# A change to a kernel

A Trainium2 kernel in raw Bass. Each change is traced through the code before it is run; then its result is given, and at the end why.

## The inputs

From the reference program:

~~~python
kernel_name = 'mk_adaln_attn_ffn_d2_seqx_r8_2a09cc'
~~~

The reference program's inputs, by name, type and shape:

~~~text
x: float32 [32, 32, 256]
itok_B_1_198: int32 [32]
itok_B_0_7: int32 [32]
cond_1: float32 [32, 1]
itok_Bx257_0_4111: int32 [32, 257]
itok_B_37_3939: int32 [32]
L0_cond_weights: float32 [200, 32, 32]
L0_attn_ln_g: float32 [256]
L0_attn_ln_b: float32 [256]
L0_attn_Wq: float32 [256, 256]
L0_attn_bq: float32 [256]
L0_attn_Wk: float32 [256, 256]
L0_attn_bk: float32 [256]
L0_attn_Wv: float32 [256, 256]
L0_attn_bv: float32 [256]
L0_attn_Wo: float32 [256, 256]
L0_attn_bo: float32 [256]
L0_cond2_Wg: float32 [256, 1024]
L0_cond2_Wu: float32 [256, 1024]
L0_cond2_Wd: float32 [1024, 256]
L0_cond2_Ag: float32 [8, 256, 16]
L0_cond2_Bg: float32 [8, 16, 1024]
L0_cond2_Au: float32 [8, 256, 16]
L0_cond2_Bu: float32 [8, 16, 1024]
L0_cond2_Ad: float32 [8, 1024, 16]
L0_cond2_Bd: float32 [8, 16, 256]
L0_ffn_w_gate: float32 [1024, 256]
L0_ffn_w_up: float32 [1024, 256]
L0_ffn_w_down: float32 [256, 1024]
L1_cond_Wq: float32 [256, 256]
L1_cond_Wk: float32 [256, 256]
L1_cond_Wv: float32 [256, 256]
L1_cond_Wo: float32 [256, 256]
L1_attn_Wq: float32 [256, 256]
L1_attn_Wk: float32 [256, 256]
L1_attn_Wv: float32 [256, 256]
L1_attn_Wo: float32 [256, 256]
L1_attn_bank_weights: float32 [16, 4]
L1_attn_memories: float32 [4, 16, 16, 16]
L1_attn_memory_norms: float32 [4, 16, 16]
L1_cond2_Wq: float32 [256, 256]
L1_cond2_Wk: float32 [128, 256]
L1_cond2_Wv: float32 [128, 256]
L1_cond2_Wo: float32 [256, 256]
L1_cond2_q_norm_scale: float32 [32]
L1_cond2_k_norm_scale: float32 [32]
L1_cond2_k_blocks: float32 [4112, 4, 16, 32]
L1_cond2_v_blocks: float32 [4112, 4, 16, 32]
L1_ffn_Wr: float32 [16, 256]
L1_ffn_bias: float32 [16]
L1_ffn_Wg: float32 [16, 256, 128]
L1_ffn_Wu: float32 [16, 256, 128]
L1_ffn_Wd: float32 [16, 128, 256]
L1_ffn_sWg: float32 [256, 128]
L1_ffn_sWu: float32 [256, 128]
L1_ffn_sWd: float32 [128, 256]
~~~

## The kernel

This version passes the check below. Parts that the changes do not touch are left out, as marked.

~~~python
import itertools
from contextlib import ExitStack
import numpy as np
import concourse.bass as bass
from concourse import mybir
F32 = mybir.dt.float32
F32R = mybir.dt.float32r
I32 = mybir.dt.int32
U32 = mybir.dt.uint32
ALU = mybir.AluOpType
ACT = mybir.ActivationFunctionType
AXX = mybir.AxisListType.X
# ... lines 13 to 16 left out
NT = T // P
# ... lines 18 to 82 left out
def layout(i):
# ... lines 84 to 87 left out
    f["mix_table"] = i["L0_cond_weights"].reshape(-1, 32)
# ... lines 89 to 161 left out
def program(nc, small_at, x_tok_d, x_feat_d, mix_table, small_d, ints_d, wA_d, wB_d, wF_d, wG_d, wL_d, wP_d,
# ... lines 163 to 167 left out
    with ExitStack() as ctx:
        sems = {}
        def sem(name):
            if name not in sems:
                sems[name] = ctx.enter_context(nc.semaphore(name))
            return sems[name]
# ... lines 174 to 208 left out
        mix_w = cut(work, 12288, 256).rearrange("p (g f) -> p g f", g=NT)
# ... lines 210 to 220 left out
        mix_rows = int_buf(NT)
# ... lines 222 to 262 left out
        class Attention:
# ... lines 264 to 273 left out
            def wait(self, engine, name, count):
                engine.wait_ge(self.s(name), count + (0 if self.biased else ATT_TOTAL[name]))
# ... lines 276 to 561 left out
        class Gated:
# ... lines 563 to 589 left out
            def count(self, name, n):
                for layer in self.earlier:
                    n += (4 if name in ("out", "x_hi", "x_lo") else
                          layer.n_splits if name in ("gu_hi", "gu_lo", "dn_hi", "dn_lo") else
                          0 if name in ("z_done", "z_ready", "z_hi", "z_lo", "zd_ready", "sum_done") else layer.n_units)
                return n
            def wait(self, engine, name, n):
                engine.wait_ge(self.s(name), self.count(name, n))
# ... lines 598 to 1413 left out
        def page_scalar(act):
# ... lines 1415 to 1491 left out
            for b in range(B):
# ... lines 1493 to 1502 left out
                if b == 24:
                    act.wait_ge(sem("route_logit"), 5)
                    nc.scalar.activation(logit[:, PART[0]], ps[:, LOGIT_BANK, D:D + 5 * NE].rearrange("p (g e) -> p g e", e=NE), ACT.Copy)\
# ... lines 1506 to 1527 left out
        def after(n, t=work, top=[r0 + 704]):
# ... lines 1529 to 1531 left out
        PART = (slice(0, 5), slice(5, NT))
        part_len = [s.stop - s.start for s in PART]
        own = after(2 * part_len[0] * NE).rearrange("p (c g e) -> p c g e", c=2, e=NE)
        before = after(P)
# ... lines 1536 to 1541 left out
        rows_of = [rows_both[:, c] for c in range(2)]
# ... lines 1543 to 1595 left out
        def route_half(dve, h):
            tt, ts, stt = nc.vector.tensor_tensor, nc.vector.tensor_scalar, nc.vector.scalar_tensor_tensor
            reduce = nc.vector.tensor_reduce
            g, n_part = PART[h], part_len[h]
# ... lines 1600 to 1729 left out
                yield
            else:
                done(tt(second_delta, ahead[1], known, ALU.subtract))
                settled()
                done(tt(later, later, over_experts(second_delta), ALU.mult))
                settled()
                done(tt(place[:, g], place[:, g], later, ALU.add))
            settled()
            done(tt(own[:, :, 0:n_part], place[:, g].unsqueeze(1).to_broadcast([P, 2, n_part, NE]), pick[:, :, g], ALU.mult))
            yield
            settled()
            done(reduce(placef[:, :, g], own[:, :, 0:n_part], AXX, ALU.add))
            yield
            settled()
            nc.vector.tensor_copy(placei[:, :, g], placef[:, :, g]).then_inc(sem("route_place"), 1)
            state["route_step"] = step[0]
        def first_columns(dve):
            for c in range(2):
                nc.vector.tensor_copy(rows_of[c][:, :, D + 1].bitcast(I32), token_id[:, c * NT:(c + 1) * NT])\
                    .then_inc(sem("route_step1"), 1)
            for c in range(2):
                nc.vector.tensor_tensor(rows_of[c][:, PART[0], D], rst[:, PART[0], c], rst[:, PART[0], 4], ALU.mult)\
                    .then_inc(sem("route_step1"), 1)
        def route_vector(dve):
            for _ in state["first_half"]:
                pass
            for _ in route_half(dve, 1):
                pass
        def over_vector(dve):
            tt, ts = nc.vector.tensor_tensor, nc.vector.tensor_scalar
            step = [state["route_step"]]
            def link(ins):
                ins.then_inc(sem("route_step1"), 1)
                step[0] += 1
                dve.wait_ge(sem("route_step1"), step[0])
            by_tile = lambda a: a.unsqueeze(1).to_broadcast([P, NOVER, NE])
            number = ebase[:, 0:NOVER].unsqueeze(2).to_broadcast([P, NOVER, NE])
            link(tt(tiles[1], tiles[1], tiles[0], ALU.subtract))
            link(nc.vector.scalar_tensor_tensor(ahead[1], ahead[1], upto[0][:, NE - 1:NE], ahead[0], ALU.add, ALU.subtract))
            link(nc.vector.scalar_tensor_tensor(upto[1], tiles[1], float(P), ahead[1], ALU.mult, ALU.add))
            yield
            link(tt(over_oh, by_tile(ahead[0]), number, ALU.is_le))
            yield
            for edge, sign in ((upto[0], ALU.subtract), (ahead[1], ALU.add), (upto[1], ALU.subtract)):
                link(tt(over_b, by_tile(edge), number, ALU.is_le))
                link(tt(over_oh, over_oh, over_b, sign))
                yield
            link(tt(over_t, over_oh, by_tile(const("e16")), ALU.mult))
            yield
            link(nc.vector.tensor_reduce(jw, over_t, AXX, ALU.add))
            link(ts(jw, jw, float(P), const("slot_at"), ALU.mult, ALU.add))
            nc.vector.tensor_copy(over_w, jw).then_inc(sem("route_place"), 1)
        PIECES = (slice(0, 1), slice(1, 6), slice(6, NE), slice(NE, N_TILE))
        def tile_x(t):
            return x_tile[:, t, :]
        def tile_w(t):
            return w_low[:, t, :] if t < LOW else w_high[:, t - LOW, :] if t < NE else w_over[t - NE]
        def experts_tensor(pe):
            def turn(t):
                pe.wait_ge(sem(f"x_read{sum(t >= piece.start for piece in PIECES) - 1}"), 16)
                if t >= 2:
                    pe.wait_ge(sem("tile_x"), t - 1)
                for k in range(KC):
                    tr = nc.tensor.transpose(ps[:, 6 + t % 2, k * P:(k + 1) * P], tile_x(t)[:, k * P:(k + 1) * P], ident)
                tr.then_inc(sem("tile_turned"), 1)
            def gate_up(t):
                pe.wait_ge(sem("tile_x"), t + 1)
                if t >= NE:
                    pe.wait_ge(sem(f"w_over{(t - NE) % 3}"), 16 * ((t - NE) // 3 + 1))
                if t >= 2:
                    pe.wait_ge(sem("tile_h"), t - 1)
                for m in range(2):
                    for k in range(KC):
                        mm = nc.tensor.matmul(ps[:, t % 2, m * P:(m + 1) * P], tile_w(t)[:, (2 * m + k) * P:(2 * m + k + 1) * P],
                                              x_turned[:, t % 2, k * P:(k + 1) * P], start=(k == 0), stop=(k == KC - 1))
                mm.then_inc(sem("tile_gu"), 1)
            def down(t):
                pe.wait_ge(sem("tile_h"), t + 1)
                if t >= 2:
                    pe.wait_ge(sem("tile_y"), t - 1)
# ... lines 1810 to 1820 stand in the diff
                    down(t - 2)
            for q in range(4):
                pe.wait_ge(sem("chosen_sum"), q + 1)
                for k in range(KC):
                    for g in (2 * q, 2 * q + 1):
                        tr = nc.tensor.transpose(ps[:, 2 * q + k, (g % 2) * P:(g % 2 + 1) * P], chosen[:, g, 0, k * P:(k + 1) * P],
                                                 ident)
                tr.then_inc(sem("chosen_turned"), 1)
        def experts_vector(dve):
            def keep_x(t):
                dve.wait_ge(sem("tile_turned"), t + 1)
                if t >= 2:
                    dve.wait_ge(sem("tile_gu"), t - 1)
                nc.vector.tensor_copy(x_turned[:, t % 2, :], ps[:, 6 + t % 2, 0:D]).then_inc(sem("tile_x"), 1)
            def hidden(t):
                dve.wait_ge(sem("tile_act"), t + 1)
                if t >= 2:
                    dve.wait_ge(sem("tile_down"), t - 1)
                nc.vector.tensor_tensor(unit_h[:, t % 2, :], ps[:, t % 2, P:2 * P], unit[:, t % 2, :], ALU.mult)\
                    .then_inc(sem("tile_h"), 1)
            for t in range(N_TILE + 1):
                if t < N_TILE:
                    keep_x(t)
                if t >= 1:
                    hidden(t - 1)
            for q in range(5):
                if q < 4:
                    g = slice(2 * q, 2 * q + 2)
                    dve.wait_ge(sem(f"chosen{q}"), 16)
                    nc.vector.tensor_tensor(chosen[:, g, 0], chosen[:, g, 0], chosen[:, g, 1], ALU.add).then_inc(sem("chosen_sum"), 1)
                if q >= 1:
                    h = q - 1
                    dve.wait_ge(sem("chosen_turned"), h + 1)
                    to = xT[:, :, h * D:(h + 1) * D]
                    nc.vector.tensor_tensor(to, ps[:, 2 * h:2 * h + 2, 0:D], to, ALU.add).then_inc(sem("ffn_out"), 1)
        def experts_scalar(act):
            for t in range(N_TILE + 1):
                if t < N_TILE:
                    act.wait_ge(sem("tile_gu"), t + 1)
                    if t >= 2:
                        act.wait_ge(sem("tile_h"), t - 1)
                    nc.scalar.activation(unit[:, t % 2, :], ps[:, t % 2, 0:P], ACT.Silu).then_inc(sem("tile_act"), 1)
                if t >= 1:
                    u = t - 1
                    act.wait_ge(sem("tile_down"), u + 1)
                    if u == 0:
                        act.wait_ge(sem("sent"), 16 * 2 * NT)
                    if u >= 8 and u % 4 == 0:
                        act.wait_ge(sem(f"y_sent{u // 4 % 2}"), 64 * (u // 8))
                    nc.scalar.activation(y_tile[:, u % 8, :], ps[:, 4 + u % 2, 0:D], ACT.Copy, scale=tile_x(u)[:, D:D + 1])\
                        .then_inc(sem("tile_y"), 1)
        def send_half(pool, h):
            if h == 0:
                pool.wait_ge(sem("sorted_blank"), 16)
                pool.wait_ge(sem("route_step1"), 4)
            pool.wait_ge(sem("route_place"), h + 1)
            for b in range(PART[h].start // 2, (PART[h].stop + 1) // 2):
                for c in range(2):
                    pool.wait_ge(sem("rows_kept"), 2 * b + c + 1)
                    for g in range(max(2 * b, PART[h].start), min(2 * b + 2, PART[h].stop)):
                        nc.gpsimd.indirect_dma_start(
                            sorted_d, bass.IndirectOffsetOnAxis(ap=placei[:, c, g:g + 1].bitcast(U32), axis=0),
                            rows_of[c][:, g, :], None).then_inc(sem("sent"), 16)
        def experts_gpsimd(pool):
            send = nc.gpsimd.indirect_dma_start
            by = lambda rows: bass.IndirectOffsetOnAxis(ap=rows.bitcast(U32), axis=0)
            for t in range(N_TILE):
                pool.wait_ge(sem("tile_y"), t + 1)
                send(chosen_d, by(tile_x(t)[:, D + 1:ROW]), y_tile[:, t % 8, :], None, bounds_check=2 * T - 1, oob_is_err=False)\
                    .then_inc(sem(f"y_sent{t // 4 % 2}"), 16)
        def route_exponents(act, h):
            g = PART[h]
            act.wait_ge(sem(f"route_step{h}"), ROUTE_SHIFTED[h])
            nc.scalar.activation(prb[:, g], prb[:, g], ACT.Exp).then_inc(sem("route_exp"), 1)
            nc.scalar.activation(rst[:, g, 0:2], rst[:, g, 0:2], ACT.Exp).then_inc(sem("route_exp"), 1)
        def keep_rows(act, b):
            act.wait_ge(sem("rows_made"), b + 1)
            for c in range(2):
                nc.scalar.activation(rows_of[c][:, 2 * b:2 * b + 2, 0:D],
                                     ps[:, ROW_BANK[b], :].rearrange("p (g f) -> p g f", g=2), ACT.Copy)\
                    .then_inc(sem("rows_kept"), 1)
        def route_scalar(act):
            keep_rows(act, 1)
            route_exponents(act, 1)
            keep_rows(act, 2)
            keep_rows(act, 3)
        att_a = Attention(xnT, 0, ("mix_out", 0), ("ld_wA", 16), True, xT)
        att_b = Attention(xT, 2048, ("ffn_out", 4), ("ld_late", 48), False, None)
        att_b.first_wait = fold_query
        att_b.beside_tensor = lambda pe, c: lin_query(pe, 0, c)
        att_b.beside_vector = lin_first_vector
        att_b.beside_scalar = lin_first_scalar
        def weights(base, *shapes):
            got = []
            for k, n in shapes:
                got.append(cut(wbig, base, k * n).rearrange("p (k n) -> p k n", k=k))
                base += k * n
            return got
        ag, au, wguA, wdA, bd = weights(0, (KC, P), (KC, P), (2 * KC + 2, HID), (HID // P, D + P), (1, D))
        wguB, wdB = weights(wF_d.shape[1], (2 * KC, HID), (HID // P, D))
        shared = w_high[:, NE - LOW, :]
        wguE, wdE = [shared[:, a:a + n * w].rearrange("p (k n) -> p k n", k=n) for a, n, w in ((0, 2 * KC, P), (2 * D, 1, D))]
        lora = {"first": [ag, au], "down_second": bd[:, 0, :]}
        state = {}
        def prep_vector(first):
            def run(dve, i):
                if "prep" not in state:
                    state["prep"] = prep_run(dve)
                state["prep"](PREP[first + i])
            return run
        def prep_tensor(pe, i):
            if i != SPREAD_UNIT:
                return
            pe.wait_ge(sem("prep_step"), N_SPREAD)
            nc.tensor.transpose(ps[:, 3, 0:B], krow[:, 0:P], ident[0:B, 0:B])
            nc.tensor.matmul(ps[:, 3, B:NGT], last32.rearrange("p q j -> p (q j)"), row("seqdiv"), start=True, stop=True)
            nc.tensor.matmul(ps[:, 3, 64:64 + 3 * B * NWR], row("ones"), spread.rearrange("p k b s -> p (k b s)"),
                             start=True, stop=True).then_inc(sem("prep_spread"), 1)
        def angles_scalar(act, i):
            if i != 15:
                return
            act.wait_ge(sem("prep_step"), N_PREP)
            nc.scalar.activation(sinb.rearrange("p g f -> p (g f)"), ang[:, :], ACT.Sin).then_inc(sem("rope_ready"), 1)
            nc.scalar.activation(cosb.rearrange("p g f -> p (g f)"), angc[:, :], ACT.Sin).then_inc(sem("rope_ready"), 1)
            lin_coef_scalar(act)
        def gather(dst, table, rows, bound=None):
            return nc.gpsimd.indirect_dma_start(
                dst, None, table, bass.IndirectOffsetOnAxis(ap=rows.bitcast(U32), axis=0),
                **({} if bound is None else {"bounds_check": bound, "oob_is_err": False}))
        def cached_rows(pool, i):
            if i == 0:
                pool.wait_ge(sem("ffn_z_done"), 4)
                pool.wait_ge(sem("prep_step"), N_SPREAD + 3)
            for t in range(i * B // UNITS, (i + 1) * B // UNITS):
                gather(kv[:, t, :], cache, key_rowi[:, t:t + 1]).then_inc(sem("cached"), 16)
        ffn_a = Gated([], xT, wguA, wdA, HID // P, ("att_out", 0), "ld_wF", ("att_pv_done", NT), ("att_pv_done", NT),
                      lora=lora, out_to=yT, extra_tensor=prep_tensor, extra_vector=prep_vector(0))
        ffn_b = Gated([ffn_a], yT, wguB, wdB, HID // P, ("ffn_out", 0), "ld_wG", ("ffn_up_done", 15), ("ffn_down_done", 15),
                      add=True, out_to=xT, extra_vector=prep_vector(UNITS), extra_scalar=angles_scalar, extra_gpsimd=cached_rows)
        ffn_a.following, ffn_b.early = ffn_b, 1
        moe = Gated([ffn_a, ffn_b], None, None, wdE, 1, None, "ld_wE", None, None)
        SHARED_BANK, SUM_BANK = ((7, LOGIT_BANK), (3, 2)), ((0, 1), (4, 5))
        def shared_tensor(pe):
            gu = shared_gu.rearrange("p (k m j) -> p k m j", k=KC, m=2)
            def gate_up(n):
                for m in range(2):
                    if SHARED_BANK[n][m] == LOGIT_BANK:
                        pe.wait_ge(sem("route_step1"), ROUTE_BIASED[1])
                    if SHARED_BANK[n][m] == 2:
                        pe.wait_ge(sem("route_place"), 2)
                    for k in range(KC):
                        mm = nc.tensor.matmul(ps[:, SHARED_BANK[n][m], :], gu[:, k, m, :], oT[:, k, n * HALF:(n + 1) * HALF],
                                              start=(k == 0), stop=(k == KC - 1))
                    mm.then_inc(sem("ffn_gate_done" if m == 0 else "ffn_up_done"), 1)
            def down(n):
                moe.wait(pe, "h_ready", n + 1)
                for oc in range(KC):
# ... lines 1978 to 1987 stand in the diff
            next(over)
            next(over)
            for n in range(2):
                moe.wait(dve, "up_done", n + 1)
                moe.wait(dve, "act_ready", n + 1)
                nc.vector.tensor_tensor(hid[:, n, :], ps[:, SHARED_BANK[n][1], :], gated[:, n, :], ALU.mult)\
                    .then_inc(sem("ffn_h_ready"), 1)
                next(over)
                next(over)
            for n in range(2):
                moe.wait(dve, "down_done", n + 1)
                for oc in range(KC):
                    to = xT[:, oc, n * HALF:(n + 1) * HALF]
                    nc.vector.tensor_tensor(to, ps[:, SUM_BANK[n][oc], :], to, ALU.add).then_inc(sem("ffn_out"), 1)
            for _ in over:
                pass
        def shared_scalar(act):
            for n in range(2):
                moe.wait(act, "gate_done", n + 1)
                nc.scalar.activation(gated[:, n, :], ps[:, SHARED_BANK[n][0], :], ACT.Silu).then_inc(sem("ffn_act_ready"), 1)
        block = ctx.enter_context(nc.Block())
        @block.sync
        def _(sp):
            sp.dma_start(ints[:, :], ints_d).then_inc(sem("ld_ints"), 16)
            sp.dma_start(x_tok.rearrange("p g f -> p (g f)"), x_tok_d).then_inc(sem("ld_x_tok"), 16)
            sp.dma_start(small[:, 0:n_early], small_d[:, 0:n_early]).then_inc(sem("ld_early"), 16)
            for pair in range(NT // 2):
                sp.wait_ge(sem(f"mix_gather{pair}"), 32)
                if pair == 1:
                    sp.dma_start(wmid[:, 0:2048], wA_d).then_inc(sem("ld_wA"), 16)
            sp.dma_start(small[:, n_early:], small_d[:, n_early:]).then_inc(sem("ld_small"), 16)
            sp.dma_start(xT.rearrange("p c t -> p (c t)"), x_feat_d).then_inc(sem("ld_x_feat"), 16)
            n = wF_d.shape[1]
            pieces = 3
            cuts = [n * i // pieces for i in range(pieces + 1)]
            for i in range(pieces):
                sp.wait_ge(sem("att_scores_done"), i + 1)
                sp.dma_start(wbig[:, cuts[i]:cuts[i + 1]], wF_d[:, cuts[i]:cuts[i + 1]]).then_inc(sem("ld_wF"), 16)
            sp.wait_ge(sem("att_scores_done"), 4)
            sp.dma_start(wbig[:, n:n + wG_d.shape[1]], wG_d).then_inc(sem("ld_wG"), 16)
            sp.dma_start(wmid[:, 2048:4096], wB_d).then_inc(sem("ld_late"), 16)
            sp.dma_start(wmid[:, 4096:4096 + wL_d.shape[1]], wL_d).then_inc(sem("ld_late"), 16)
            sp.dma_start(wrt[:, :], wR_d).then_inc(sem("ld_late"), 16)
            sp.wait_ge(sem("att_out"), ATT_TOTAL["out"])
            sp.dma_start(sorted_d.rearrange("(t p) f -> p t f", p=P),
                         blank.unsqueeze(1).to_broadcast([P, N_TILE, ROW])).then_inc(sem("sorted_blank"), 16)
            sp.wait_ge(sem("ffn_out"), 8)
            sp.dma_start(wpage, wP_d).then_inc(sem("ld_wP"), 16)
            sp.dma_start(shared_gu, wE_d[NE * P:(NE + 1) * P, 0:2 * D]).then_inc(sem("ld_wP"), 16)
            for n in range(2):
                sp.wait_ge(sem("page_rot"), n + 1)
                sp.wait_ge(sem("page_v_raw"), n + 1)
                sp.dma_start(new_kv[n * HALF:(n + 1) * HALF, :].rearrange("(g p) f -> p g f", p=P),
                             newkv[:, 4 * n:4 * n + 4, :]).then_inc(sem("page_new"), 16)
            sp.wait_ge(sem("lin_scaled"), 16)
            sp.wait_ge(sem("lin_mem"), 4)
            sp.wait_ge(sem("overlay2"), 16 * 10)
            sp.wait_ge(sem("overlay3"), 16 * 10)
            by_expert = wE_d.rearrange("(e p) f -> p e f", p=P)
            sp.dma_start(w_high, by_expert[:, LOW:NE + 1, :]).then_inc(sem("ld_wE"), 16)
            sp.dma_start(w_low, by_expert[:, 0:LOW, :]).then_inc(sem("ld_wE_low"), 16)
            sp.wait_ge(sem("sent"), 16 * 2 * NT)
            sp.wait_ge(sem("page_pv"), B // 4)
            for n, t in enumerate(PIECES):
                sp.dma_start(x_tile[:, t, :], sorted_d.rearrange("(t p) f -> p t f", p=P)[:, t, :]).then_inc(sem(f"x_read{n}"), 16)
            sp.wait_ge(sem("route_place"), 3)
            sp.wait_ge(sem("ffn_out"), moe.count("out", 4))
            for j in range(NOVER):
                if j >= 3:
                    sp.wait_ge(sem(f"w_over{j % 3}"), 16 * (j // 3))
                row = nc.sync.value_load(over_w[0:1, j:j + 1], min_val=0, max_val=NE * P)
                sp.dma_start(w_over[j], wE_d[bass.ds(row, P), :]).then_inc(sem(f"w_over{j % 3}"), 16)
            sp.wait_ge(sem("y_sent0"), 16 * 16)
            sp.wait_ge(sem("y_sent1"), 16 * 15)
            for q in range(4):
                sp.dma_start(chosen[:, 2 * q:2 * q + 2].rearrange("p g c f -> p g (c f)"),
                             chosen_d.rearrange("(g p c) f -> p g (c f)", c=2, p=P)[:, 2 * q:2 * q + 2])\
                    .then_inc(sem(f"chosen{q}"), 16)
            for q in range(4):
                sp.wait_ge(sem("ffn_out"), moe.count("out", 4 + q + 1))
                sp.dma_start(out.rearrange("(c p) t -> p c t", p=P)[:, :, q * D:(q + 1) * D],
                             xT[:, :, q * D:(q + 1) * D]).then_inc(sem("stored"), 16)
            sp.wait_ge(sem("stored"), 64)
        @block.gpsimd
        def _(pool):
            pool.wait_ge(sem("mix_rows"), 1)
            for g in range(NT):
                gather(mix_w[:, g, :], mix_table, mix_rows[:, g:g + 1]).then_inc(sem(f"mix_gather{g // 2}"), 16)
            att_a.gpsimd(pool)
            ffn_a.gpsimd(pool)
            ffn_b.gpsimd(pool)
            pool.wait_ge(sem("ffn_down_done"), ffn_b.count("down_done", 16))
            nc.gpsimd.memset(vpar.rearrange("p g a h d -> p (g a h d)"), 0.0).then_inc(sem("zeroed"), 1)
            nc.gpsimd.memset(pdiag.rearrange("p r h q -> p (r h q)"), 0.0).then_inc(sem("zeroed"), 1)
            pool.wait_ge(sem("cached"), 16 * B)
            att_b.gpsimd(pool)
            pool.wait_ge(sem("att_pv_done"), 2 * NT)
            nc.gpsimd.tensor_tensor(token_low, const("token").unsqueeze(1).to_broadcast([P, 3, P]),
                                    const("quad")[:, 0:3].unsqueeze(2).to_broadcast([P, 3, P]), ALU.mult)\
                .then_inc(sem("page_token"), 1)
            nc.gpsimd.tensor_tensor(token_high, const("token"), const("quad")[:, 3:4].to_broadcast([P, P]), ALU.mult)\
                .then_inc(sem("page_token"), 1)
            pool.wait_ge(sem("prep_step"), N_PREP)
            order = [t for q4 in range(B // 4) for t in [B + q4] + list(range(4 * q4, 4 * q4 + 4))]
            pool.wait_ge(sem("page_new"), 32)
            pool.wait_ge(sem("page_rot"), 2)
            for n, t in enumerate(order):
                q4 = n // 5
                if q4 >= 4 and n % 5 == 0:
                    pool.wait_ge(sem(f"overlay{q4 % 4}"), 16 * 5)
                gather(kv[:, t, :], new_kv, new_rowi[:, t:t + 1], T - 1).then_inc(sem(f"overlay{q4 % 4}"), 16)
            send_half(pool, 0)
            send_half(pool, 1)
            experts_gpsimd(pool)
        @block.scalar
        def _(act):
            act.wait_ge(sem("masks"), 1)
            z = zeros.unsqueeze(1).to_broadcast([P, 8, 512])
            nc.scalar.activation(vpar.rearrange("p g a h d -> p g (a h d)"), z, ACT.Copy).then_inc(sem("zeroed"), 1)
            nc.scalar.activation(pdiag.rearrange("p r h q -> p (r h q)").rearrange("p (k x) -> p k x", k=8), z, ACT.Copy)\
                .then_inc(sem("zeroed"), 1)
            for h in range(2):
                act.wait_ge(sem("mix_var"), h + 1)
                nc.scalar.activation(rstd[:, 4 * h:4 * h + 4], rstd[:, 4 * h:4 * h + 4], ACT.Sqrt)\
                    .then_inc(sem("mix_sqrt"), 1)
            att_a.scalar(act)
            ffn_a.scalar(act)
            ffn_b.scalar(act)
            act.wait_ge(sem("ffn_down_done"), ffn_b.count("down_done", 16))
            att_b.scalar(act)
            lin_scalar(act)
            page_scalar(act)
            route_scalar(act)
            shared_scalar(act)
            experts_scalar(act)
        @block.vector
        def _(dve):
            nc.vector.memset(zeros, 0.0).then_inc(sem("masks"), 1)
            dve.wait_ge(sem("ld_ints"), 16)
            nc.vector.scalar_tensor_tensor(mix_rows, ints[:, 0:NT], 32.0, ints[:, ints_d.shape[1] - NT:ints_d.shape[1]],
                                           ALU.mult, ALU.add).then_inc(sem("mix_rows"), 1)
            dve.wait_ge(sem("ld_early"), 16)
            nc.vector.tensor_scalar(admask[:, :], ints[:, 2 * NT:2 * NT + B], const("adapter"), None, ALU.is_equal)\
                .then_inc(sem("masks"), 1)
            nc.vector.memset(blank[:, 0:D + 1], 0.0).then_inc(sem("masks"), 1)
            nc.vector.tensor_copy(blank[:, D + 1:ROW].bitcast(I32), no_token).then_inc(sem("masks"), 1)
            nc.vector.tensor_scalar(temps[:, :], const("temp"), 4.0, 0.25, ALU.min, ALU.mult).then_inc(sem("masks"), 1)
            def mix_moments(pair):
                dve.wait_ge(sem("mixed"), 2 * pair + 2)
                for g in (2 * pair, 2 * pair + 1):
                    nc.vector.bn_stats(stats[:, g, :], ps[:, pair, (g % 2) * D:(g % 2 + 1) * D]).then_inc(sem("mix_moments"), 1)
                for g in (2 * pair, 2 * pair + 1):
                    dve.wait_ge(sem("mix_moments"), 4 * pair + g % 2 + 1)
                    nc.vector.bn_aggr(meanvar[:, g, :], stats[:, g, :]).then_inc(sem("mix_moments"), 1)
            def mix_normalize(h):
                q = slice(4 * h, 4 * h + 4)
                dve.wait_ge(sem("mix_moments"), 8 * h + 8)
                nc.vector.tensor_scalar(rstd[:, q], meanvar[:, q, 1], 1e-5, None, ALU.add).then_inc(sem("mix_var"), 1)
                dve.wait_ge(sem("mix_sqrt"), h + 1)
                nc.vector.reciprocal(rstd[:, q], rstd[:, q]).then_inc(sem("mix_rstd"), 1)
                dve.wait_ge(sem("mix_rstd"), h + 1)
                for g in range(4 * h, 4 * h + 4):
                    nc.vector.tensor_scalar(xn_tok[:, g, :], ps[:, g // 2, (g % 2) * D:(g % 2 + 1) * D],
                                            meanvar[:, g, 0:1], rstd[:, g:g + 1], ALU.subtract, ALU.mult)\
                        .then_inc(sem("mix_norm"), 1)
            def mix_affine(h):
                for c in range(KC):
                    dve.wait_ge(sem("mix_turned"), 2 * h + c + 1)
                    nc.vector.tensor_scalar(xnT[:, c, h * HALF:(h + 1) * HALF], ps[:, 4 + 2 * c + h, :],
                                            const("ln_g")[:, c:c + 1], const("ln_b")[:, c:c + 1], ALU.mult, ALU.add)\
                        .then_inc(sem("mix_out"), 1)
            mix_moments(0)
            mix_moments(1)
            mix_normalize(0)
            mix_moments(2)
            mix_affine(0)
            mix_moments(3)
            mix_normalize(1)
            mix_affine(1)
            att_a.vector(dve)
            dve.wait_ge(sem("masks"), 5)
            ffn_a.vector(dve)
            ffn_b.vector(dve)
            lin_coef(dve)
            keep_fold(dve)
            att_b.vector(dve)
            lin_vector(dve)
            page_vector(dve)
            route_vector(dve)
            shared_vector(dve)
            experts_vector(dve)
        @block.tensor
        def _(pe):
            pe.wait_ge(sem("ld_x_tok"), 16)
            def mix(g):
                pe.wait_ge(sem(f"mix_gather{g // 2}"), 32)
                for j in range(4):
                    q = slice(32 * j, 32 * j + 32)
                    mm = nc.tensor.matmul(ps[q, g // 2, (g % 2) * D:(g % 2 + 1) * D], mix_w[q, g, :], x_tok[q, g, :],
                                          start=True, stop=True)
                mm.then_inc(sem("mixed"), 1)
            def mix_turn(h):
                for c in range(KC):
                    for g in range(4 * h, 4 * h + 4):
                        pe.wait_ge(sem("mix_norm"), g + 1)
                        tr = nc.tensor.transpose(ps[:, 4 + 2 * c + h, (g % 4) * P:(g % 4 + 1) * P],
                                                 xn_tok[:, g, c * P:(c + 1) * P], ident)
                    tr.then_inc(sem("mix_turned"), 1)
            for g in range(6):
                mix(g)
            pe.wait_ge(sem("ld_early"), 16)
            mix_turn(0)
            mix(6)
            mix(7)
            att_a.second_input = lambda: mix_turn(1)
            att_a.tensor(pe)
            ffn_a.tensor(pe)
            ffn_b.tensor(pe)
            att_b.tensor(pe)
            lin_tensor(pe)
            page_tensor(pe)
            route_tensor(pe)
            shared_tensor(pe)
            experts_tensor(pe)
def kernel(**inputs):
    import concourse.bacc as _bacc
    from concourse.bass_utils import run_bass_kernel_spmd as _run
    nc = _bacc.Bacc("TRN2", target_bir_lowering=False, num_devices=1)
    arrays, args = {}, []
    packed, small_at = layout({k: np.asarray(v) for k, v in inputs.items()})
    for name in ("x_tok", "x_feat", "mix_table", "small", "ints", "wA", "wB", "wF", "wG", "wL", "wP", "cache", "wR", "wE"):
        a = np.ascontiguousarray(packed[name])
        arrays[f"in_{name}_dram"] = a
        args.append(nc.dram_tensor(f"in_{name}_dram", a.shape, mybir.dt.from_np(a.dtype), kind="ExternalInput").ap())
    args.append(nc.dram_tensor("out_0_dram", (D, T), F32, kind="ExternalOutput").ap())
    program(nc, small_at, *args)
    r = _run(nc, [arrays], core_ids=[0])
    return r.results[0]["out_0_dram"].T.reshape(B, S, D)
~~~

## The check

Each version is built for the chip and then run in the instruction-level simulator with its race detector on. The run must end, and the outputs must be finite and agree with the reference within bounds. A version can fail by a data race, a semaphore race, a deadlock, NaN or inf, wrong values, a read of memory that it has not written, or a refusal by the build. The simulator fills memory that was never written with NaN and refuses most reads of bytes that still belong to an earlier tile.

## Change 1, to the kernel above

~~~diff
--- before.py
+++ after.py
@@ -1810,11 +1810,12 @@
                 nc.tensor.matmul(ps[:, 4 + t % 2, 0:D], unit_h[:, t % 2, :], tile_w(t)[:, 2 * D:3 * D], start=True, stop=True)\
                     .then_inc(sem("tile_down"), 1)
             pe.wait_ge(sem("ffn_h_ready"), moe.count("h_ready", 2))
-            pe.wait_ge(sem("ffn_out"), moe.count("out", 4))
-            pe.wait_ge(sem("ld_wE_low"), 16)
             for t in range(N_TILE + 2):
                 if t < N_TILE:
                     turn(t)
+                if t == 1:
+                    pe.wait_ge(sem("ffn_out"), moe.count("out", 4))
+                    pe.wait_ge(sem("ld_wE_low"), 16)
                 if 1 <= t <= N_TILE:
                     gate_up(t - 1)
                 if t >= 2:
@@ -1978,10 +1979,13 @@
                     mm = nc.tensor.matmul(ps[:, SUM_BANK[n][oc], :], wdE[:, 0, oc * P:(oc + 1) * P], hid[:, n, :], start=True, stop=True)
                 mm.then_inc(sem("ffn_down_done"), 1)
             gate_up(0)
+            pe.wait_ge(sem("sent"), 16 * 8)
             gate_up(1)
             pe.wait_ge(sem("rows_kept"), 8)
             pe.wait_ge(sem("ld_wE"), 16)
+            pe.wait_ge(sem("sent"), 16 * 12)
             down(0)
+            pe.wait_ge(sem("sent"), 16 * 15)
             down(1)
         def shared_vector(dve):
             over = over_vector(dve)
~~~

### Trace

1. The diff, hunk by hunk.
- `experts_tensor`: the waits on `ffn_out` and `ld_wE_low` move from before the loop to t == 1, between `turn(1)` and `gate_up(0)`. `turn(0)` and `turn(1)` may now run before them; they touch PSUM banks 6 and 7, `x_tile` and `ident`.
- `shared_tensor`: PE gains three waits on `sent`: 128 before `gate_up(1)`, 192 before `down(0)`, 240 before `down(1)`. No buffer or shape changes.

2. Banks under the early turns. `turn(0)` writes `ps[:, 6 + t % 2, ...]`, bank 6, and `turn(1)` writes bank 7. `SHARED_BANK` is `((7, LOGIT_BANK), (3, 2))` and `SUM_BANK` is `((0, 1), (4, 5))`. Could an engine still be reading bank 7 or LOGIT_BANK? Bank 7 is read by the Silu for n = 0, which increments `ffn_act_ready`. The vector multiply waits for that, reads LOGIT_BANK and increments `ffn_h_ready`. PE still waits `ffn_h_ready` for 2 before the loop, so both reads have finished. The sums that may still be running read banks 0, 1, 4 and 5, which differ from 6 and 7. Closed.

3. First reuse of the sum banks. `gate_up(0)` writes bank 0 at t = 1, after the moved `ffn_out` wait for 4 more sums. `gate_up(1)` (bank 1) and `down(0)` (bank 4) come at t = 2, and `down(1)` (bank 5) at t = 3. All follow the wait in PE program order. `tile_w(0)` is first read in `gate_up(0)`, after `ld_wE_low` reaches 16. The last trips are unchanged.

4. Inputs of the early turns. `turn(0)` waits `x_read0`, and `turn(1)` counts starts 0 and 1 and waits `x_read1`; each semaphore has one DMA. `keep_x(0)` may now precede `ld_wE_low`, but on the vector queue it follows `shared_vector`. It writes `x_turned`, whose allocation is left out, so an alias cannot be tested here. No printed line shows a conflict.

5. Can the new waits hang PE? `send_half(pool, 0)` has g = 0..4: 4 + 4 + 2 = 10 DMAs, 160 counts. `send_half(pool, 1)` has g = 5, then 6 and 7: 2 + 4 = 6 DMAs. The total is 16 DMAs, 256, matching `16 * 2 * NT` with NT = 8. So 128, 192 and 240 are reachable. Pool needs `route_place` 1 and 2 and `rows_kept` up to 8. Those come from `route_vector` and `route_scalar`, as far as the printed lines show, which precede `shared_vector` and `shared_scalar`, and from `route_tensor`, which precedes `shared_tensor` on PE. The blanking DMA is issued by SP long before. No printed dependency returns to the paused PE instructions, so no deadlock is shown.

6. Which increments meet `sent >= 128`? Every send is `nc.gpsimd.indirect_dma_start(...).then_inc(sem("sent"), 16)`. Within half 0, Pool waits only on `rows_kept` between groups, never on `sent`. When `rows_kept` is 6, DMAs 1 to 10 can all be in flight. Value 128 needs eight full increments out of ten or more issued. Must they be the first eight? The Trainium skill on DMA says a DMA is split over SDMA engines that finish independently, and that nothing orders DMAs across engines. It warns that when two DMAs in flight share a semaphore, an intermediate threshold can pass on the later one's completions. So DMAs 9 and 10 can supply part of the count while DMA 8 is unfinished.

7. The other thresholds. At 192, twelve of sixteen DMAs can meet the wait. Pool waits for `route_place` 2 and then issues 11 to 16 without waiting for 11 and 12 to land. At 240, any fifteen of sixteen can meet the wait. No line delays DMA 13 until the 192 wait has passed, or DMA 16 until the 240 wait has passed. All three waits are ambiguous.

8. Does an existing wait share that form? The printed older waits on `sent`, on SP and scalar, both ask for 256, the full total, which only all sixteen can meet. `y_sent` at u = 8 asks for 64 from t = 0..3; the next increment of `y_sent0` is t = 8, held back by `tile_y`. `overlay` asks for all five of its group, and `chosen` and `x_read` have one semaphore per DMA. The new waits depart from this.

9. Does anything read data on the strength of 128, 192 or 240? The matmuls that follow read `gu`, `oT`, `wdE` and `hid`, none written by a send. Values should stay correct. The fault is in the semaphore protocol.

10. Weighing. The moved waits look safe on the printed lines, and no hang appears. The earliest fault is `pe.wait_ge(sem("sent"), 16 * 8)`, a threshold that different unordered DMA completions can meet; 192 and 240 repeat it. The forecast is a semaphore race. The remaining doubt is whether the detector treats one Pool queue's completions as ordered.

Verdict before the run: it fails with a semaphore race (chance of passing: 22 in 100).

### Result

The version failed with a semaphore race.

~~~text
SemaphoreRace: PE (I-6641) waits for semaphore $127 sent >= 128, which can be met by Pool (I-849) (incremented it to 16), Pool (I-852) (incremented it to 32), Pool (I-856) (incremented it to 48), Pool (I-859) (incremented it to 64), Pool (I-863) (incremented it to 80), Pool (I-866) (incremented it to 96), Pool (I-870) (incremented it to 112), Pool (I-873) (incremented it to 128) and also by Pool (I-856) (incremented it to 48), Pool (I-859) (incremented it to 64), Pool (I-863) (incremented it to 80), Pool (I-866) (incremented it to 96), Pool (I-870) (incremented it to 112), Pool (I-873) (incremented it to 128), Pool (I-877) (incremented it to 144), Pool (I-881) (incremented it to 160): on hardware the wait may pass after either.
~~~

## Trying a fix

Steps 6 and 7 found it: PE's `sent >= 128` is met by sends 1 to 8, or by 3 to 10 (Pool I-856 to I-881). Pool must let the counted sends land before issuing sends 9, 13 and 16; this covers 192 and 240 and keeps PE's waits.

~~~diff
--- before.py
+++ after.py
@@ -1880,4 +1880,6 @@
                     pool.wait_ge(sem("rows_kept"), 2 * b + c + 1)
                     for g in range(max(2 * b, PART[h].start), min(2 * b + 2, PART[h].stop)):
+                        if (c, g) in ((0, 4), (0, 6), (1, 7)):
+                            pool.wait_ge(sem("sent"), 16 * (2 * g + c))
                         nc.gpsimd.indirect_dma_start(
                             sorted_d, bass.IndirectOffsetOnAxis(ap=placei[:, c, g:g + 1].bitcast(U32), axis=0),
~~~

The pairs (0, 4), (0, 6) and (1, 7) are sends 9, 13 and 16, so `16 * (2 * g + c)` gives 128, 192 and 240, the full totals issued so far. Every later increment is ordered after the counted ones. Pool's waits need only DMAs already issued, so no cycle arises. The remaining risk is a hidden fault in the early turns, such as an alias of `x_turned` in left-out lines. Chance of passing: 88 in 100.

The patched version passed the check.

The pass confirms that the three Pool waits remove the semaphore race; they were not tested one by one, and the patched version was not run on a chip. No fault from the feared `x_turned` alias, a guess at left-out lines, appeared. "Pool must let the counted sends land" is too strong: separate semaphores would do. The patch orders more than needed: Pool issues in order, so sends 9 to 12 start only after 1 to 8 have landed, 13 to 15 after 1 to 12, and 16 after 1 to 15. On the printed lines nothing but PE's three added waits needs that order.

## Why change 1 failed

The rule behind the message, for DMA increments such as these, is that an uncounted increment is safe only if it is ordered after the wait or after the increments that the wait counted; sends 9 and 10 were ordered after neither. The Trainium skill's DMA page says DMAs in flight can fill each other's count.

On a chip the wait could pass on either set, but the printed matmuls behind it read nothing a send writes, and the passing kernel had no such wait there. Readers of `sorted_d` still waited for 256, which needs all sixteen. So only the checker objects (not run).

The trace in hindsight. Steps 6 and 7 decided it.

Two steps are false in part. Step 6 says that 128 "needs eight full increments". The message counts whole sends, but by the Trainium skill's DMA page a send's 16 arrives on a chip as single counts from the engines, so parts of several sends can make up 128. Step 5 says of `route_place` and `rows_kept` up to 8: "Those come from `route_vector` and `route_scalar`". The printed `route_scalar` calls `keep_rows` for 1, 2 and 3, which is six `rows_kept` increments; the other two come from left-out lines, and `route_place` 1 is issued from left-out lines too, so that part of the no-deadlock argument rests on them.

The result settles the doubt in step 10: for this wait, the detector does not treat the increments of these sends, all on one Pool queue, as ordered among themselves. Step 7 also faults 192 and 240; the message names only 128, so those were not shown to fail by themselves. The patched version keeps all three PE waits and orders the later sends behind the counted ones.

To carry over. When a wait asks for part of the increments of one semaphore, check that every increment it does not count is ordered after the wait or after the counted increments. If one is not, give each awaited group its own semaphore and wait for that group's full total, make the issuer wait for the counted increments or for the wait itself before it goes on, or drop the wait if nothing depends on it.
